# A change to a kernel

A Trainium2 kernel in raw Bass. Each change is traced through the code before it is run; then its result is given, and at the end why.

## The inputs

The reference program's inputs, by name, type and shape:

~~~text
x: float32 [1, 1024, 128]
ctx_1024: float32 [1, 6404, 128]
g_xattn: float32 [1]
g_ffn: float32 [1]
L0_xattn_Wq: float32 [128, 128]
L0_xattn_Wkv: float32 [16, 128]
L0_xattn_Wc: float32 [128, 128]
L0_ffn_rW1: float32 [128, 512]
L0_ffn_rb1: float32 [512]
L0_ffn_rW2: float32 [512, 512]
L0_ffn_rb2: float32 [512]
L0_ffn_rW3: float32 [512, 8]
L0_ffn_rb3: float32 [8]
L0_ffn_eW1: float32 [8, 128, 512]
L0_ffn_eb1: float32 [8, 512]
L0_ffn_eW2: float32 [8, 512, 128]
L0_ffn_eb2: float32 [8, 128]
~~~

## The kernel

This version passes the check below. Parts that the changes do not touch are left out, as marked.

~~~python
from contextlib import ExitStack
import concourse.bass as bass
from concourse import mybir
F32 = mybir.dt.float32
F32R = mybir.dt.float32r
BF16 = mybir.dt.bfloat16
U32 = mybir.dt.uint32
ALU = mybir.AluOpType
ACT = mybir.ActivationFunctionType
AX = mybir.AxisListType
P = 128
D = 128
TOK = 1024
NT = TOK // P
M = 6404
PAIRS = M // 2
NKV = -(-PAIRS // P)
TAIL = PAIRS - (NKV - 1) * P
H, DH = 16, 8
HALF = 512
NL = TOK // HALF
SCALE = 1.0 / (DH ** 0.5)
EPS = 1e-5
HID = 4 * D
KH = HID // P
E, TOPK = 8, 2
CAP = int(TOK / E * 1.25)
SLOTS = E * CAP
NS = SLOTS // P
NG, GH = 4, 4
RS = 32
W = 256
NQ = TOK // W
# ... lines 34 to 36 left out
CH_ENDS = [2 * -(-PAIRS * (c + 1) // (2 * NCH)) for c in range(NCH)]
# ... lines 38 to 40 left out
NKG = -(-PAIRS // HALF)
# ... lines 42 to 46 left out
def program(nc, x, ctx_mem, g_xattn, g_ffn, Wq, Wkv, Wc, rW1, rb1, rW2, rb2, rW3, rb3, eW1, eb1, eW2, eb2, out):
# ... lines 48 to 51 left out
    with ExitStack() as stack:
        def sb(name, shape, dt=F32):
            return stack.enter_context(nc.sbuf_tensor(name, shape, dt))
        def sem(name):
            return stack.enter_context(nc.semaphore(name))
        ps = stack.enter_context(nc.psum_tensor("ps", [P, 8 * HALF], F32))
        def bank(b, n=1):
            return ps[:, b * HALF:(b + n) * HALF]
        ident = sb("ident", [P, P])
        ones = sb("ones", [P, P])
        below = sb("below", [P, P])
        x_sb = sb("x_sb", [P, NT, D])
        consts = sb("consts", [P, HALF])
# ... lines 65 to 71 stand in the diff
        var_eps = sb("var_eps", [P, NT])
        rstd = sb("rstd", [P, NT])
        minus_half = sb("minus_half", [P, NT])
# ... lines 75 to 81 stand in the diff
        ew2_sb = sb("ew2_sb", [P, E, KH, D])
        iota_i = sb("iota_i", [P, P], mybir.dt.int32)
        iota1 = sb("iota1", [P, P])
        thr = sb("thr", [P, NS])
        attention = ExitStack()
        def sba(name, shape, dt=F32):
            return attention.enter_context(nc.sbuf_tensor(name, shape, dt))
        kv_nat = sba("kv_nat", [P, NKV, 2, D])
        shared = sba("shared", [P, 4 * PAIRS], F32R)
        kvt_hi = (shared[:, 0:PAIRS], shared[:, PAIRS:2 * PAIRS])
        kvt_lo = (shared[:, 2 * PAIRS:3 * PAIRS], shared[:, 3 * PAIRS:4 * PAIRS])
# ... lines 93 to 95 left out
        bias_nat = sba("bias_nat", [E * KH + 2 * KH + E, P])
# ... lines 97 to 99 left out
        q_rows = sba("q_rows", [P, NG, TOK], F32R)
        with ExitStack() as early:
            gain = early.enter_context(nc.sbuf_tensor("gain", [P, 3, CHUNK], F32))
            q_nat = early.enter_context(nc.sbuf_tensor("q_nat", [P, NT, D], F32))
            sel_hi = early.enter_context(nc.sbuf_tensor("sel_hi", [P, H, RS], F32R))
            sel_lo = early.enter_context(nc.sbuf_tensor("sel_lo", [P, H, RS], F32R))
            pick_p = early.enter_context(nc.sbuf_tensor("pick_p", [P, NT, P], BF16))
        k_blk = sba("k_blk", [P, GH, TOK], F32R)
        q_hi = sba("q_hi", [P, TOK], F32R)
        q_lo = sba("q_lo", [P, TOK], F32R)
# ... lines 110 to 125 left out
        id_row = sba("id_row", [P, TOK])
        own = sba("own", [P, P])
        not_earlier = sba("not_earlier", [P, P])
        junk = sba("junk", [P, TOK], BF16)
# ... lines 130 to 157 left out
        nm_hi = shared[0:H, 0:TOK]
        nm_lo = shared[0:H, TOK:2 * TOK]
        kd_a = shared[:, 2 * TOK:2 * TOK + HALF]
# ... lines 161 to 163 left out
        m_all = (kv_flat[:, 0:PAIRS], kv_flat[:, PAIRS:2 * PAIRS])
        probs = [s[:, 0:GH * W].rearrange("p (j l) -> p j l", j=GH)
                 for s in (kv_flat, kv_flat[:, GH * W:], kv_flat[:, 20 * W:], id_row)]
        av = kv_flat[:, 8 * W:16 * W].rearrange("p (a g l) -> p a g l", a=2, g=NG)
        mem = kv_flat[:, 16 * W:16 * W + TOK].rearrange("p (t d) -> p t d", t=NT)
        memT = kv_flat[:, 16 * W + TOK:16 * W + 2 * TOK]
        k_dense = kv_flat[:, 0:TOK]
# ... lines 171 to 176 stand in the diff
        attention.close()
        routed = sb("routed", [P, NS, D])
        dT = sb("dT", [P, SLOTS])
# ... lines 180 to 186 stand in the diff
        m8 = sb("m8", [P, NT, 8])
        i8 = sb("i8", [P, NT, 8], U32)
        i8f = sb("i8f", [P, TOPK, NT])
        e8 = sb("e8", [P, NT, 8])
# ... lines 191 to 205 left out
        tok1_i = sb("tok1_i", [P, TOK], mybir.dt.int32)
        tok1_row = sb("tok1_row", [P, TOK])
# ... lines 208 to 222 left out
        xn_rows = nc.dram_tensor("xn_rows", [TOK, D], F32)
# ... lines 224 to 227 left out
        s_x = [sem(f"x_loaded{half}") for half in range(NL)]; s_kv = [sem(f"kv_loaded{j}") for j in range(6)]
        s_small = sem("small_loaded"); s_wql = sem("wq_loaded"); s_w = sem("weights_loaded")
        s_const = sem("pool_consts");
        s_cT = sem("consts_transposed"); s_cs = sem("consts_copied")
        s_ve = sem("variance_ready"); s_rstd = sem("rstd_ready"); s_xn = sem("xn_ready")
        s_xT = sem("xn_transposed"); s_xTs = sem("xnT_copied"); s_qp = sem("q_projected")
        s_qhi = sem("q_hi_ready"); s_qlo = sem("q_lo_ready")
        s_kvT = sem("kv_transposed"); s_khi = sem("kvt_hi_ready"); s_klo = sem("kvt_lo_ready")
        s_sc = sem("scores_ready"); s_scd = sem("score_gains_product"); s_rl = sem("gains_ready"); s_qn = sem("q_nat_ready"); s_pair = [sem("pair0_gathered"), sem("pair1_gathered")]; s_kd = sem("pairs_differenced"); s_qnp = sem("q_nat_product"); s_dots = sem("pair_products_ready"); s_kz = sem("key_blocks_zeroed"); s_scu = sem("scores_used"); s_idx = sem("idx_ready")
        s_diag = sem("diag_ready"); s_row = sem("id_row_product"); s_rowc = sem("id_row_copied")
        s_q4 = sem("q_rows_product"); s_qa = sem("q_rows_ready"); s_cr = sem("best_chunk_ready"); s_mst = [sem(f"m_rows_stored{i}") for i in range(SEARCHED)]; s_ch = [sem("chunk0_gathered"), sem("chunk1_gathered")]; s_own = sem("own_row_ready"); s_at = sem("winning_pair_ready"); s_dot = sem("dot_ready"); s_hits = sem("hits_ready")
        s_first = sem("first_ready"); s_slot = sem("slots_product"); s_pk = sem("picks_ready")
        s_rows = sem("rows_product"); s_count = sem("row_count_ready"); s_idxc = sem("row_list_ready")
        s_mem = [sem(f"mem_gathered{j}") for j in range(4)]
        s_mT = sem("mem_transposed"); s_mTs = sem("memT_copied"); s_mkv = sem("mkv_product")
        s_ka = sem("keys_rounded"); s_kb = sem("key_blocks01_ready"); s_kdn = sem("keys_dense"); s_kb_act = sem("key_block2_ready"); s_kb_pool = sem("key_block3_ready"); s_kdd = sem("key_differences_dense"); s_kdb_act = sem("key_difference_block2"); s_kdb_pool = sem("key_difference_block3"); s_vp = sem("values_product"); s_vx = sem("weighted_values_ready"); s_md = sem("memT_differences"); s_kdp = sem("key_differences_product"); s_kda = sem("key_differences_rounded"); s_kdb = sem("key_difference_blocks"); s_p1d = sem("rises_product"); s_p1r = sem("rises_ready")
        s_p1 = sem("logits_for_max_ready"); s_p1u = sem("logits_for_max_used")
        s_nmrow = [sem(f"minus_max_row{L}") for L in range(NQ)]
        s_lg = sem("logits_ready"); s_ex = sem("probs_ready"); s_avd = sem("av_done"); s_avc = sem("av_copied")
        s_avT = sem("av_transposed"); s_att = sem("att_ready"); s_attT = sem("att_transposed"); s_attTs = sem("attT_copied")
# ... lines 248 to 253 stand in the diff
        s_xst = sem("xn_rows_stored"); s_pb = sem("place_picks_ready"); s_iw = sem("info_weights_ready"); s_pw = sem("weight_picks_ready"); s_inw = sem("info_weights_product"); s_in = sem("info_product")
        s_tokr = sem("slot_rows_ready"); s_rt = [sem(f"routed_gathered{t}") for t in range(NS)]
        s_dT = sem("routed_transposed"); s_dTs = sem("dT_copied")
        s_e1 = sem("expert_hidden_products"); s_e1s = sem("expert_hidden_ready")
        s_e2 = sem("expert_out_products"); s_e2s = sem("expert_out_ready")
        s_eT = sem("expert_out_turned"); s_eh = sem("expert_rows_rounded"); s_eo = sem("expert_rows_ready")
        s_cmb = sem("combined"); s_acc = sem("rows_added"); s_fin = sem("out_rows_ready"); s_out = sem("out_stored")
        block = stack.enter_context(nc.Block())
# ... lines 262 to 266 left out
        def item_of(e, k):
            return KH * e + k + turned_for[e].stop
        def item_of_turn(t):
            e = next(e for e in range(E) if t in turned_for[e])
            return KH * e + t
# ... lines 272 to 299 left out
        def weighed_at(T, u):
            b = 3 if T == 3 else 2
            return range(u - b, u) if u and u % b == 0 and u <= NQ * NG * T else range(0)
        def rises_before(T, m):
            return sum(by_rise(T, k) for k in range(m))
        def max_turns(T):
            jobs = max_jobs(T)
            return [jobs.index((TQ * (q + 1) - 1, None)) + 1 for q in range(NQ)]
        def jobs_at(T, step):
            first, last = opening_of(T), (NQ - 1) * NG * T - 2
# ... lines 310 to 316 stand in the diff
                eng.reg_load(reg, n_rows[0:1, 0:1])
                n = eng.snap(reg, min_val=1, max_val=TOK)
                with eng.If(n <= 3 * P):
                    emit(3)
# ... lines 321 to 326 left out
        def _(sp):
            for half in range(NL):
                sp.dma_start(x_sb[:, 4 * half:4 * half + 4, :],
                             xf[half * HALF:(half + 1) * HALF, :].rearrange("(t p) d -> p t d", p=P)).then_inc(s_x[half], 16)
            for j in range(5):
                rows = kv_pairs[j * KV_PIECE * P:(j + 1) * KV_PIECE * P, :]
                sp.dma_start(kv_nat[:, j * KV_PIECE:(j + 1) * KV_PIECE].rearrange("p t two d -> p t (two d)"),
                             rows.rearrange("(t p) d -> p t d", p=P)).then_inc(s_kv[j], 16)
            sp.dma_start(kv_nat[0:TAIL, NKV - 1].rearrange("p two d -> p (two d)"),
                         kv_pairs[(NKV - 1) * P:PAIRS, :]).then_inc(s_kv[5], 16)
            for i in range(SEARCHED):
                for c in range(NCH):
                    sp.wait_ge(s_scu, i * NCH + c + 1)
                    sp.dma_start(m_rows[i].rearrange("(p c) k -> p c k", c=NCH)[:, c, :],
                                 m_all[i % 2][:, c * STEP:c * STEP + CHUNK]).then_inc(s_mst[i], 16)
            def minus_max_rows(T):
                for q, done in enumerate(max_turns(T)):
                    sp.wait_ge(s_p1u, done)
                    cols = slice(q * W, (q + 1) * W)
                    for r, src in ((3 * DH, nm_hi), (3 * DH + 1, nm_lo)):
# ... lines 347 to 354 stand in the diff
                    if q == 1:
                        sp.dma_start(ew2_sb[:], eW2.rearrange("e (k p) c -> p e k c", p=P)).then_inc(s_w, 16)
            by_count(sp, minus_max_rows)
            for half in range(NL):
                sp.wait_ge(s_xn, NT + 4 * (half + 1))
                sp.dma_start(xn_rows[half * HALF:(half + 1) * HALF, :].rearrange("(t p) d -> p t d", p=P),
                             xn[:, 4 * half:4 * half + 4, :]).then_inc(s_xst, 16)
            for c in range(NT // 2):
                sp.wait_ge(s_fin, 2 * c + 2)
                sp.dma_start(outf[2 * c * P:2 * (c + 1) * P, :].rearrange("(t p) d -> p t d", p=P),
                             fin[:, 2 * c:2 * c + 2, :]).then_inc(s_out, 16)
            sp.wait_ge(s_out, 16 * NT // 2)
        @block.gpsimd
        def _(pool):
# ... lines 369 to 380 left out
            for half in range(NL):
                pool.wait_ge(s_ve, half + 1)
                t = slice(4 * half, 4 * half + 4)
# ... lines 384 to 386 left out
            for j in range(6):
                pool.wait_ge(s_kv[j], 16)
                r, tiles = (P, slice(j * KV_PIECE, (j + 1) * KV_PIECE)) if j < 5 else (TAIL, slice(NKV - 1, NKV))
                pool.tensor_tensor(kv_nat[0:r, tiles, 1, :], kv_nat[0:r, tiles, 1, :], kv_nat[0:r, tiles, 0, :],
                                   ALU.subtract).then_inc(s_kd, 1)
# ... lines 392 to 405 left out
            for k, r in enumerate((DH, 2 * DH, 3 * DH, 3 * DH + 2)):
                link(pool.tensor_scalar(ge[:, 4 + k:5 + k], rr[:], float(r), None, ALU.is_ge))
            link(pool.tensor_tensor(k_low[:], ge[:, 5:6], ge[:, 6:7], ALU.subtract))
            link(pool.tensor_tensor(k_one[:], ge[:, 6:7], ge[:, 7:8], ALU.subtract))
# ... lines 410 to 432 left out
            def products_of(i):
                b2 = i % 2
                pool.wait_ge(s_pair[b2], 16 * (i // 2 + 1))
                link(pool.tensor_tensor(pair[:, b2, D:], pair[:, b2, D:], pair[:, b2, 0:D], ALU.subtract))
# ... lines 437 to 446 left out
            def own_row(i):
# ... lines 448 to 450 left out
                pool.tensor_tensor(own[:], id_row[:, i * P:(i + 1) * P], not_earlier[:], ALU.add).then_inc(s_own, 1)
# ... lines 452 to 482 left out
            def gather(T):
# ... lines 484 to 490 left out
                r = slice(3 * RS, 4 * RS)
# ... lines 492 to 494 left out
                for t in range(T):
                    c = slice(t * P, (t + 1) * P)
                    pool.wait_ge(s_kdn, t + 1)
                    pool.tensor_copy(k_blk[r, 3, c], k_dense[r, c]).then_inc(s_kb_pool, 1)
                    pool.wait_ge(s_kb_pool, t + 1)
# ... lines 500 to 505 stand in the diff
                t = slice(4 * half, 4 * half + 4)
                pool.tensor_tensor(rstd[:, t], var_eps[:, t], minus_half[:, t], ALU.pow).then_inc(s_rstd, 1)
            pool.wait_ge(s_x1, NT)
# ... lines 509 to 512 left out
            for k in range(TOPK):
                link(pool.tensor_scalar(tile_of[:, k * NT:(k + 1) * NT], tok1[:], tok1[:, 0:1], 1.0 / P,
                                        ALU.subtract, ALU.mult))
            link(pool.tensor_copy(iota1_b[:], iota1[:]))
            pool.sem_inc(s_tok, 1)
            link(pool.iota(tok1_i[:], pattern=[[1, TOK]], base=1, channel_multiplier=0))
            pool.tensor_copy(tok1_row[:], tok1_i[:]).then_inc(s_tok, 1)
            pool.wait_ge(s_xst, 16 * NL)
# ... lines 521 to 528 left out
        def _(act):
# ... lines 530 to 532 left out
            act.dma_start(bias_nat[0:E * KH, :], eb1.rearrange("e (k p) -> (e k) p", p=P)).then_inc(s_small, 16)
            act.dma_start(bias_nat[E * KH:E * KH + KH, :], rb1.rearrange("(k p) -> k p", p=P)).then_inc(s_small, 16)
            act.dma_start(bias_nat[E * KH + KH:E * KH + 2 * KH, :], rb2.rearrange("(k p) -> k p", p=P)).then_inc(s_small, 16)
# ... lines 536 to 538 left out
            act.dma_start(bias_nat[E * KH + 2 * KH:, :], eb2).then_inc(s_small, 16)
            act.wait_ge(s_cT, 1)
            act.copy(consts[:, 0:D], ps[:, 3 * HALF:3 * HALF + D]).then_inc(s_cs, 1)
            def round_kv(jobs):
                for k in jobs:
                    g, part = divmod(k, 2)
                    act.wait_ge(s_kvT, k + 1)
                    cols = slice(g * HALF, min((g + 1) * HALF, PAIRS))
                    act.copy(kvt_hi[part][:, cols], ps[:, (6 + part) * HALF:(6 + part) * HALF + cols.stop - cols.start]
                             ).then_inc(s_khi, 1)
            def copy_turned(half):
                act.wait_ge(s_xT, half + 1)
                act.copy(xnT[:, half * HALF:(half + 1) * HALF], bank(q_bank[half])).then_inc(s_xTs, 1)
            def round_q(half):
                act.wait_ge(s_qp, half + 1)
                act.copy(q_hi[:, half * HALF:(half + 1) * HALF], bank(q_bank[half])).then_inc(s_qhi, 1)
            def copy_q_nat(half):
                act.wait_ge(s_qnp, half + 1)
                act.copy(q_nat[:, 4 * half:4 * half + 4, :], bank(6).rearrange("p (t e) -> p t e", t=4)).then_inc(s_qn, 1)
# ... lines 558 to 562 left out
            def index_row(i):
                act.wait_ge(s_row, i + 1)
                act.copy(id_row[:, i * P:(i + 1) * P], ps[:, 6 * HALF:6 * HALF + P]).then_inc(s_rowc, 1)
            def side_jobs(i):
                g, half = (i - 1) // NL, (i - 1) % NL
                act.wait_ge(s_q4, i)
                act.copy(q_rows[:, g, half * HALF:(half + 1) * HALF], bank(7)).then_inc(s_qa, 1)
            for i in range(NT):
                for c, (start, end) in enumerate(CHUNKS):
# ... lines 572 to 578 left out
                    act.activation(gain[:, m % 3, 0:end - start], ps[:, b:b + end - start], ACT.Relu).then_inc(s_rl, 1)
# ... lines 580 to 589 left out
                if i == 0:
                    copy_q_nat(0)
                    act.wait_ge(s_cT, 2)
                    act.copy(consts[:, D:C_ROW + 10], ps[:, 7 * HALF + D:7 * HALF + C_ROW + 10]).then_inc(s_cs, 1)
                    act.wait_ge(s_cs, 2)
                    act.activation(gates[:], consts[:, C_ROW + E:C_ROW + E + 2], ACT.Tanh).then_inc(s_cs, 1)
                    act.wait_ge(s_const, 5)
                    act.copy(wk_rep[:, :, 0:3 * DH].rearrange("p j (r d) -> p j r d", r=3),
                             consts[:, C_WKV:C_WKV + DH].unsqueeze(1).unsqueeze(1).broadcast_to([P, GH, 3, DH])
                             ).then_inc(s_cs, 1)
                    head_dims = ident[:].rearrange("p (h d) -> p h d", h=H)
                    for r in (0, 2):
                        act.copy(sel_hi[:, :, r * DH:(r + 1) * DH], head_dims).then_inc(s_cs, 1)
                    act.copy(sel_lo[:, :, DH:2 * DH], head_dims).then_inc(s_cs, 1)
            side_jobs(NT)
# ... lines 605 to 616 stand in the diff
                               ACT.Identity, scale=0.0).then_inc(s_kz, 1)
                block2 = slice(2 * RS, 3 * RS)
                def key_block(t):
                    c = slice(t * P, (t + 1) * P)
                    act.wait_ge(s_kdn, t + 1)
                    act.copy(k_blk[block2, 2, c], k_dense[block2, c]).then_inc(s_kb_act, 1)
                act.wait_ge(s_kz, 1)
                for t in range(T + 1):
                    if t < T:
                        act.wait_ge(s_mT, t + 1)
                        act.copy(memT[:, t * P:(t + 1) * P], ps[:, (t % 2) * HALF:(t % 2) * HALF + P]).then_inc(s_mTs, 1)
                    if t:
# ... lines 629 to 632 left out
                        act.activation(k_a[:, (t - 1) % 2, :], ps[:, b * HALF:b * HALF + P], ACT.Identity,
                                       scale=k_sgn[:, 0:1], bias=k_one[:, 0:1]).then_inc(s_ka, 1)
# ... lines 635 to 641 left out
                act.copy(kd_blk[block2, 2, 0:T * P // 2], kd_dense[block2, 0:T * P // 2]).then_inc(s_kdb_act, 1)
                steps, n = NG * T, 0
                def rise_of(m):
                    if by_rise(T, m):
# ... lines 646 to 648 left out
                        act.activation(rise[:, m % 4, 0:w], ps[:, b:b + w], ACT.Relu).then_inc(s_p1r, 1)
                for m in jobs_at(T, -1):
                    rise_of(m)
                def copy_av(group):
                    q, g = divmod(group, NG)
                    act.wait_ge(s_avd, (group + 1) * T)
                    if q >= 2:
                        act.wait_ge(s_avT, TQ * (q - 1))
# ... lines 657 to 664 stand in the diff
                            act.copy(attT[:], ps[:, 7 * HALF:7 * HALF + P]).then_inc(s_attTs, 1)
                        take = jobs_at(T, (period - 1) * steps + s) if period <= NQ else ()
                        if period <= NQ:
                            u = (period - 1) * steps + s
                            if u >= len(probs):
                                act.wait_ge(s_avd, u - len(probs) + 1)
                            for b in range(GH // HB):
                                act.wait_ge(s_lg, n + 1)
                                act.activation(probs[u % len(probs)][:, b * HB:(b + 1) * HB, :], bank(logit_banks(T)[n % len(logit_banks(T))]), ACT.Exp,
                                               scale=SCALE).then_inc(s_ex, 1)
                                n += 1
                                for m in (take[(len(take) + 1) // 2:] if b else take[:(len(take) + 1) // 2]):
                                    rise_of(m)
                        u = (period - 1) * steps + s
                        if u and s % T == 0 and u // T <= NQ * NG:
# ... lines 680 to 693 stand in the diff
                hidden_rows(2, 1, k)
            act.wait_ge(s_m8, NL)
            act.activation(e8[:], below_top[:], ACT.Exp).then_inc(s_e8, 1)
            for e in range(E + 2):
                for t in (turned_for[e] if e < E else ()):
                    act.wait_ge(s_dT, t + 1)
                    b = (3 + item_of_turn(t) % 2) * HALF
                    act.copy(dT[:, t * P:(t + 1) * P], ps[:, b:b + P]).then_inc(s_dTs, 1)
                for k in (range(KH) if e < E else ()):
                    if k == 0 and e >= 2:
                        act.wait_ge(s_e2, e - 1)
                    act.wait_ge(s_e1, KH * e + k + 1)
                    b = 3 + item_of(e, k) % 2
                    act.activation(hh[:, e % 2, k, :], ps[:, b * HALF:b * HALF + CAP], ACT.Relu,
                                   bias=consts[:, C_B + KH * e + k:C_B + KH * e + k + 1]).then_inc(s_e1s, 1)
                if e >= 2 and e - 2 in groups:
                    act.wait_ge(s_iw, 1)
                    act.wait_ge(s_eT, groups.index(e - 2) + 1)
                    for n, t in enumerate(done_with[e - 2]):
# ... lines 713 to 715 left out
        def _(dve):
# ... lines 717 to 721 left out
            def normalise(src, tiles, phase):
                dve.wait_ge(s_rstd, phase)
                for i in tiles:
                    dve.tensor_scalar(xn[:, i, :], src[:, i, :], mv[:, i, 0:1], rstd[:, i:i + 1],
                                      ALU.subtract, ALU.mult).then_inc(s_xn, 1)
            link(dve.memset(best[:], LOWEST))
            for half in range(NL):
# ... lines 729 to 737 left out
                t = slice(4 * half, 4 * half + 4)
                dve.tensor_scalar(var_eps[:, t], mv[:, t, 1], EPS, None, ALU.add).then_inc(s_ve, 1)
            normalise(x_sb, range(4), 1)
            def kvt_lows(jobs):
                for k in jobs:
                    g, part = divmod(k, 2)
                    dve.wait_ge(s_khi, k + 1)
                    cols = slice(g * HALF, min((g + 1) * HALF, PAIRS))
                    dve.tensor_tensor(kvt_lo[part][:, cols], ps[:, (6 + part) * HALF:(6 + part) * HALF + cols.stop - cols.start],
                                      kvt_hi[part][:, cols], ALU.subtract).then_inc(s_klo, 1)
            def low_q(half):
                dve.wait_ge(s_qhi, half + 1)
                cols = slice(half * HALF, (half + 1) * HALF)
                dve.tensor_tensor(q_lo[:, cols], bank(q_bank[half]), q_hi[:, cols], ALU.subtract).then_inc(s_qlo, 1)
# ... lines 752 to 757 left out
            def hits_of(i):
                if i:
# ... lines 760 to 762 left out
                    dve.tensor_scalar(junk[:, P:P + i * P], id_row[:, 0:i * P], idxf[:, i:i + 1], 0.0, ALU.is_equal,
# ... lines 764 to 777 left out
            for i in range(NT):
# ... lines 779 to 815 left out
                else:
                    link(dve.max(best8[:, b2, 1, :], best[:, b2, 2, :]))
                    dve.max_index(at8[:, b2, 1, :], best8[:, b2, 1, :], m_all[b2][:, MID:PAIRS]).then_inc(s_idx, 1)
# ... lines 819 to 821 left out
                    link(dve.scalar_tensor_tensor(out=apart[:], in0=at8[:, b2, 1, 0:1], scalar=float(MID),
                                                  in1=at8[:, b2, 0, 0:1], op0=ALU.add, op1=ALU.subtract))
# ... lines 824 to 828 left out
            link(dve.tensor_tensor(pair[:, b2, D:], pair[:, b2, D:], pair[:, b2, 0:D], ALU.subtract))
# ... lines 830 to 837 left out
            link(dve.tensor_scalar(junk[:, P:P + i * P], id_row[:, 0:i * P], idxf[:, i:i + 1], 0.0, ALU.is_equal,
                                   ALU.add, accum_out=hits_a[:, i:i + 1]))
            dve.wait_ge(s_rowc, NT)
            link(dve.tensor_tensor(own[:], id_row[:, i * P:(i + 1) * P], not_earlier[:], ALU.add))
# ... lines 842 to 847 left out
            link(dve.tensor_tensor(idx_b[:, 1, :], idxf[:], idx_b[:, 0, :], ALU.subtract))
# ... lines 849 to 869 left out
            dve.tensor_scalar(pad[:], row_c[:, 2, :], -1.0, 1.0, ALU.mult, ALU.add).then_inc(s_dve, 1)
            link(dve.tensor_tensor(row_s[:], row_c[:, 0, :], row_c[:, 1, :], ALU.add))
            link(dve.scalar_tensor_tensor(out=row_f[:], in0=pad[:], scalar=id_row[:, 0:1], in1=row_s[:],
# ... lines 873 to 878 stand in the diff
                    n[0] += 1
                    ins.then_inc(s_dveb, 1)
                    dve.wait_ge(s_dveb, n[0])
                for t in range(T):
# ... lines 883 to 885 left out
                    dve.tensor_scalar(junk[:], id_row[:], row_f[:, t:t + 1], 0.0, ALU.is_equal, ALU.add,
# ... lines 887 to 891 left out
                for t in range(T):
                    if t == T - 1:
                        dve.wait_ge(s_mTs, T)
                        dve.tensor_tensor(memT_d[:, 0:hk], memT[:, hk:2 * hk], memT[:, 0:hk], ALU.subtract
                                          ).then_inc(s_md, 1)
                    dve.wait_ge(s_ka, t + 1)
                    c, b = slice(t * P, (t + 1) * P), (2 + t % 2) * HALF
# ... lines 899 to 902 left out
                    for j in range(2):
                        r = slice(RS * j, RS * (j + 1))
# ... lines 905 to 914 left out
                for j in range(2):
                    r = slice(RS * j, RS * (j + 1))
# ... lines 917 to 920 left out
                def max_job(m):
                    i, unit = jobs[m]
                    dve.wait_ge(s_p1, m + 1)
                    if unit is not None and by_rise(T, m):
                        dve.wait_ge(s_p1r, rises_before(T, m) + 1)
                        g, j0, j1 = unit
                        for j in range(j0, j1):
                            b, k = job_bank(T, m) * HALF + (j - j0) * hk, slice((j - j0) * hk, (j - j0 + 1) * hk)
# ... lines 929 to 933 left out
                    elif unit is not None:
                        g, j0, j1 = unit
                        b = job_bank(T, m) * HALF
                        sc, to = ps[:, b:b + T * P], mx[:, i, NG * j0 + g:NG * j0 + g + 1]
                        dve.tensor_reduce(to, sc, AX.X, ALU.max).then_inc(s_p1u, 1)
                    else:
                        c = slice(i * P, (i + 1) * P)
                        mt = ps[0:H, job_bank(T, m) * HALF:job_bank(T, m) * HALF + P]
                        link(dve.tensor_scalar(nm_hi[:, c], mt, -1.0, None, ALU.mult))
                        dve.scalar_tensor_tensor(out=nm_lo[:, c], in0=mt, scalar=-1.0, in1=nm_hi[:, c].bitcast(F32),
                                                 op0=ALU.mult, op1=ALU.subtract).then_inc(s_p1u, 1)
                for m in jobs_at(T, -1):
                    max_job(m)
                for period in range(1, NQ + 2):
                    for s in range(steps):
                        if period >= 2 and s >= 2 and s % 2 == 0 and (s - 2) // 4 < TQ:
                            i = TQ * (period - 2) + (s - 2) // 4
                            if (s - 2) % 4 == 0:
                                dve.wait_ge(s_avT, i + 1)
                                a = bank(7).rearrange("p (h d) -> p h d", h=H)
# ... lines 954 to 957 left out
                            else:
# ... lines 959 to 964 left out
                                link(dve.bn_aggr(mv[:, i, :], stats[:, i, :]))
                                if i % 4 == 3:
                                    t = slice(i - 3, i + 1)
# ... lines 968 to 977 stand in the diff
                t = slice(4 * half, 4 * half + 4)
                dve.wait_ge(s_rp, half + 1)
                for k in range(HB):
# ... lines 981 to 984 left out
                link(dve.tensor_tensor(r8[:, t, :], logits,
                                       consts[:, C_ROW:C_ROW + E].unsqueeze(1).broadcast_to([P, 4, E]), ALU.add))
# ... lines 987 to 990 left out
                dve.tensor_tensor(below_top[:, t, :], m8[:, t, :], m8[:, t, 0:1].broadcast_to([P, 4, 8]), ALU.subtract
# ... lines 992 to 1065 left out
            for e in range(E + 2):
# ... lines 1067 to 1073 left out
                if e >= 2 and e - 2 in groups:
                    rows_done += len(done_with[e - 2])
                    dve.wait_ge(s_eh, rows_done)
                    for k, t in enumerate(done_with[e - 2]):
                        dve.scalar_tensor_tensor(out=eo[:, t, 1, :], in0=ps[:, 6 * HALF + k * P:6 * HALF + (k + 1) * P],
                                                 scalar=info[:, 1, t:t + 1], in1=eo[:, t, 0, :].bitcast(F32),
                                                 op0=ALU.mult, op1=ALU.subtract).then_inc(s_eo, 1)
# ... lines 1081 to 1094 left out
        def _(pe):
# ... lines 1096 to 1099 left out
            def turn_kv(jobs):
                for k in jobs:
                    g, part = divmod(k, 2)
# ... lines 1103 to 1113 left out
            def turn_x(half):
# ... lines 1115 to 1118 left out
                last.then_inc(s_xT, 1)
            def project_q(half):
                pe.wait_ge(s_xTs, half + 1)
# ... lines 1122 to 1149 left out
            def keep_clock(b, n, some):
                for _ in range(n):
                    pe.matmul(bank(b), some[:], some[:].unsqueeze(1).broadcast_to([P, 4, P]), start=True, stop=True)
            def index_row(i):
# ... lines 1154 to 1156 left out
                else:
                    pe.wait_ge(s_qn, NL)
                pe.matmul(ps[:, 6 * HALF:6 * HALF + P], ones[:], diag[:], start=True, stop=True).then_inc(s_row, 1)
            def side_jobs(i):
                g, half = (i - 1) // NL, (i - 1) % NL
                heads, cols = slice(GH * g, GH * (g + 1)), slice(half * HALF, (half + 1) * HALF)
# ... lines 1163 to 1166 left out
                pe.matmul(bank(7), sel_hi[:, heads, :].rearrange("p j r -> p (j r)"), q_hi[:, cols], start=True, stop=False)
                pe.matmul(bank(7), sel_lo[:, heads, :].rearrange("p j r -> p (j r)"), q_lo[:, cols], start=False, stop=True
                          ).then_inc(s_q4, 1)
            for i in range(NT):
                q_h, q_l = q_hi[:, i * P:(i + 1) * P], q_lo[:, i * P:(i + 1) * P]
                for c, (start, end) in enumerate(CHUNKS):
# ... lines 1173 to 1181 left out
                    for part, done in ((1, s_scd), (0, s_sc)):
                        b = (2 * (m % 3) + part) * HALF
                        o = ps[:, b:b + end - start]
                        hi, lo = kvt_hi[part][:, start:end], kvt_lo[part][:, start:end]
                        pe.matmul(o, q_h, hi, start=True, stop=False)
                        pe.matmul(o, q_h, lo, start=False, stop=False)
                        pe.matmul(o, q_l, hi, start=False, stop=True).then_inc(done, 1)
# ... lines 1189 to 1215 left out
            keep_clock(3, 8, all_b)
            for i in range(NT):
                pe.wait_ge(s_pk, i + 1)
                last = pe.matmul(ps[:, 5 * HALF:5 * HALF + 3 * NT], pick_p[:, i, :],
# ... lines 1220 to 1239 stand in the diff
                    last = pe.transpose(ps[:, (4 + half) * HALF + t * P:(4 + half) * HALF + (t + 1) * P],
                                        xn[:, 4 * half + t, :], ident[:])
                last.then_inc(s_xT, 1)
            def attention_pe(T):
# ... lines 1244 to 1260 left out
                for k in range(T):
                    bv = 4 * HALF + k * DH
                    last = pe.matmul(ps[:, bv:bv + DH], memT[:, k * P:(k + 1) * P], consts[:, C_WKV + DH:C_WKV + 2 * DH],
# ... lines 1264 to 1288 left out
                def max_job(m):
# ... lines 1290 to 1302 left out
                    if by_rise(T, m):
                        for b, keys, done in ((job_bank(T, m) + 1, kd_blk, s_p1d), (job_bank(T, m), k_blk, s_p1)):
                            o = ps[:, b * HALF:b * HALF + hu * hk].rearrange("p (j k) -> p j k", j=hu)
                            pe.matmul(o, q_rows[:, g, i * P:(i + 1) * P], keys[:, j0:j1, 0:hk], start=True, stop=True
                                      ).then_inc(done, 1)
# ... lines 1308 to 1317 left out
                for period in range(1, NQ + 2):
                    for s in range(steps):
                        take = jobs_at(T, (period - 1) * steps + s) if period <= NQ else ()
                        if period <= NQ:
                            q = period - 1
# ... lines 1323 to 1325 left out
                            if period == 1 and s == 0:
# ... lines 1327 to 1337 left out
                                    max_job(m)
                        u = (period - 1) * steps + s
                        for v in weighed_at(T, u):
# ... lines 1341 to 1347 stand in the diff
                        if period >= 2 and s >= 1 and (s - 1) // 4 < TQ:
                            i = TQ * (period - 2) + (s - 1) // 4
                            part = (s - 1) % 4
                            if part == 0:
                                pe.wait_ge(s_avc, NG * (period - 1))
                                if i:
                                    pe.wait_ge(s_x1, i)
                                for g in range(NG):
                                    last = pe.transpose(ps[:, b7 + g * P:b7 + (g + 1) * P],
                                                        av[:, period % 2, g, (i % TQ) * P:(i % TQ + 1) * P], ident[:])
                                last.then_inc(s_avT, 1)
                            elif part == 1:
                                pe.wait_ge(s_att, i + 1)
                                pe.transpose(ps[:, b7:b7 + P], att[:], ident[:]).then_inc(s_attT, 1)
                            elif part == 2:
                                pe.wait_ge(s_attTs, i + 1)
# ... lines 1364 to 1377 stand in the diff
                    last = pe.matmul(ps[RS * c:RS * (c + 1), (4 + half) * HALF:(5 + half) * HALF], rw3_sb[:, c, :],
                                     h2[:, c, half * HALF:(half + 1) * HALF], start=True, stop=True,
                                     skip_group_check=True)
                last.then_inc(s_rp, 1)
            def router_logits(half):
                pe.wait_ge(s_fold, 1)
                for i in range(4 * half, 4 * half + 4):
                    if i % 2 == 0:
                        pe.wait_ge(s_rps, i // 2 + 1)
                    o = (6 + half) * HALF + (i % 4) * E
# ... lines 1388 to 1397 stand in the diff
            keep_clock(0, 10, iota1_b)
            pe.wait_ge(s_mask, 1)
            pe.matmul(ps[:, 5 * HALF:5 * HALF + NT * E], below[:], counts[0][:, 4:, :].rearrange("p t e -> p (t e)"),
# ... lines 1401 to 1411 left out
            def slot_free(item):
                if item >= 2:
                    before = item - 2
                    e = next(e for e in range(E) if before < KH * (e + 1) + turned_for[e].stop)
                    first = KH * e + turned_for[e].start
# ... lines 1417 to 1428 left out
            for e in range(E + 3):
# ... lines 1430 to 1435 left out
                for k in range(KH):
# ... lines 1437 to 1442 left out
                    if 1 <= e <= E:
                        pe.wait_ge(s_e1s, KH * (e - 1) + k + 1)
                        if e >= 2 and k == 0:
                            pe.wait_ge(s_e2s, e - 1)
                        last = pe.matmul(ps[:, 5 * HALF:5 * HALF + CAP], ew2_sb[:, e - 1, k, :], hh[:, (e - 1) % 2, k, :],
                                         start=(k == 0), stop=(k == KH - 1))
                        if k == KH - 1:
# ... lines 1450 to 1454 left out
                if e >= 2 and e - 2 in groups:
# ... lines 1456 to 1460 left out
                    for n, t in enumerate(done_with[e - 2]):
                        last = pe.transpose(ps[:, 6 * HALF + n * P:6 * HALF + (n + 1) * P], eoT[:, t * P:(t + 1) * P], ident[:])
                    last.then_inc(s_eT, 1)
                if e >= 3 and e - 3 in groups:
                    pe.wait_ge(s_eo, rows_done)
                    for t in done_with[e - 3]:
                        for i in range(NT):
                            c = combine_at(i)
                            last = pe.matmul(ps[:, c:c + 2 * D], get[:, t, i * P:(i + 1) * P],
# ... lines 1470 to 1490 left out
~~~

## The check

Each version is built for the chip and then run in the instruction-level simulator with its race detector on. The run must end, and the outputs must be finite and agree with the reference within bounds. A version can fail by a data race, a semaphore race, a deadlock, NaN or inf, wrong values, a read of memory that it has not written, or a refusal by the build. The simulator fills memory that was never written with NaN and refuses most reads of bytes that still belong to an earlier tile.

## Change 1, to the kernel above

~~~diff
--- before.py
+++ after.py
@@ -65,7 +65,10 @@
         C_WQ, C_WC, C_WKV, C_B, C_ROW = 0, 128, 256, 272, 320
         gates = sb("gates", [P, 2])
         xn = sb("xn", [P, NT, D])
-        xnT = sb("xnT", [P, TOK])
+        with ExitStack() as queries:
+            xnT = queries.enter_context(nc.sbuf_tensor("xnT", [P, TOK], F32))
+        xn_hi = sb("xn_hi", [P, HALF], F32R)
+        xn_lo = sb("xn_lo", [P, HALF], F32R)
         x1 = sb("x1", [P, NT, D])
         stats = sb("stats", [P, NT, 6])
         mv = sb("mv", [P, NT, 2])
@@ -75,7 +78,9 @@
         iota8 = sb("iota8", [P, E])
         iota8_i = sb("iota8_i", [P, E], mybir.dt.int32)
         rw1_sb = sb("rw1_sb", [P, HID])
-        rw2_sb = sb("rw2_sb", [P, KH, HID])
+        with ExitStack() as loaded:
+            rw2_sb = loaded.enter_context(nc.sbuf_tensor("rw2_sb", [P, KH, HID], F32))
+        rw2_lo = sb("rw2_lo", [P, KH * HID], F32R)
         rw3_sb = sb("rw3_sb", [P, KH, RS])
         fold = sb("fold", [P, E])
         ew1_sb = sb("ew1_sb", [P, E, HID])
@@ -171,6 +176,9 @@
         kd_dense = kv_flat[:, TOK:TOK + HALF]
         memT_d = kv_flat[:, 16 * W + 2 * TOK:16 * W + 2 * TOK + HALF]
         rise = kv_flat[:, 16 * W:16 * W + 4 * HALF].rearrange("p (b k) -> p b k", b=4)
+        rw1_hi, rw1_lo = q_hi[:, 0:HID], q_lo[:, 0:HID]
+        rw2_hi = shared[:, PAIRS * 2 + HALF:PAIRS * 2 + HALF + KH * HID]
+        h1_f = id_row[:].rearrange("p (b l) -> p b l", b=2)
         rden = sba("rden", [P, H])
         att = sba("att", [P, D])
         attT = sba("attT", [P, P])
@@ -180,7 +188,8 @@
         hh = sb("hh", [P, 2, KH, CAP])
         eoT = sb("eoT", [P, SLOTS])
         with ExitStack() as hidden:
-            h1 = hidden.enter_context(nc.sbuf_tensor("h1", [P, KH, TOK], F32))
+            h1_hi = hidden.enter_context(nc.sbuf_tensor("h1_hi", [P, KH, HALF], F32R))
+            h1_lo = hidden.enter_context(nc.sbuf_tensor("h1_lo", [P, KH, HALF], F32R))
             h2 = hidden.enter_context(nc.sbuf_tensor("h2", [P, KH, TOK], F32))
         get = sb("get", [P, NS, TOK], F32R)
         r8 = sb("r8", [P, NT, E])
@@ -248,6 +257,8 @@
         s_wc = sem("projected"); s_x1 = sem("x1_ready")
         s_dve = sem("dve_step"); s_dveb = sem("dve_attention_step"); s_pool = sem("pool_step")
         s_h1 = sem("h1_products"); s_h1s = sem("h1_ready"); s_h2 = sem("h2_products"); s_h2s = sem("h2_ready")
+        s_rwl = sem("router_weights_loaded"); s_rwh = sem("router_weights_rounded"); s_rws = sem("router_weights_split")
+        s_xl = sem("xn_low_ready"); s_h1f = sem("h1_unrounded"); s_h1l = sem("h1_low_ready")
         s_rz = sem("router_columns_zeroed"); s_rp = sem("router_chunk_products"); s_rps = sem("router_chunks_copied"); s_fold = sem("fold_ready")
         s_r = sem("router_logits"); s_m8 = sem("router_sorted"); s_e8 = sem("router_exp")
         s_mask = sem("mask_ready"); s_pos = sem("positions_ready"); s_tok = sem("token_numbers_ready")
@@ -310,7 +321,13 @@
             def upto(x):
                 return first + -(-(len(max_jobs(T)) - first) * min(x + 1, last) // last)
             return range(0 if step < 0 else upto(step - 1), upto(step))
-        HIDDEN_AT = {0: [(1, 0)], 1: [(1, 1), (1, 2)], 2: [(1, 3)], 4: [(2, 0)], 6: [(2, 1)], 8: [(2, 2)]}
+        HI, LO = 0, 1
+        HIDDEN_AT = {0: [(1, 0, HI)], 1: [(1, 0, LO), (1, 1, HI), (1, 1, LO), (1, 2, HI), (1, 2, LO)],
+                     2: [(1, 3, HI), (1, 3, LO)], 4: [(2, 0, HI), (2, 0, LO)], 6: [(2, 1, HI), (2, 1, LO)],
+                     8: [(2, 2, HI), (2, 2, LO)]}
+        SECOND_HALF = ((0, HI), (1, HI), (0, LO), (1, LO), (2, HI), (2, LO), (3, HI), (3, LO))
+        def rows_at(s):
+            return [(layer, k) for layer, k, part in HIDDEN_AT.get(s, ()) if part == LO]
         def by_count(eng, emit):
             with eng.register("rows_" + str(eng.engine).split(".")[-1]) as reg:
                 eng.wait_ge(s_count, 1)
@@ -347,8 +364,8 @@
                         sp.dma_start(q_rows[r:P:RS, :, cols].bitcast(F32), src[:, cols].bitcast(F32)
                                      ).then_inc(s_nmrow[q], 16)
                     if q == 0:
-                        sp.dma_start(rw1_sb[:], rW1).then_inc(s_w, 16)
-                        sp.dma_start(rw2_sb[:], rW2.rearrange("(k p) n -> p k n", p=P)).then_inc(s_w, 16)
+                        sp.dma_start(rw1_sb[:], rW1).then_inc(s_rwl, 16)
+                        sp.dma_start(rw2_sb[:], rW2.rearrange("(k p) n -> p k n", p=P)).then_inc(s_rwl, 16)
                         sp.wait_ge(s_rz, 1)
                         sp.dma_start(rw3_sb[:, :, 0:E], rW3.rearrange("(k p) n -> p k n", p=P)).then_inc(s_w, 16)
                         sp.dma_start(ew1_sb[:], eW1.rearrange("e c h -> c e h")).then_inc(s_w, 16)
@@ -500,6 +517,14 @@
                 pool.wait_ge(s_kdd, 1)
                 pool.tensor_copy(kd_blk[r, 3, 0:T * P // 2], kd_dense[r, 0:T * P // 2]).then_inc(s_kdb_pool, 1)
                 pool.wait_ge(s_kdb_pool, 1)
+                pool.wait_ge(s_rwl, 16 * 2)
+                for k in range(KH + 1):
+                    raw, hi, lo = ((rw1_sb[:], rw1_hi, rw1_lo) if k == 0 else
+                                   (rw2_sb[:, k - 1, :], rw2_hi[:, (k - 1) * HID:k * HID], rw2_lo[:, (k - 1) * HID:k * HID]))
+                    pool.tensor_copy(hi, raw).then_inc(s_rwh, 1)
+                    pool.wait_ge(s_rwh, k + 1)
+                    pool.tensor_tensor(lo, raw, hi.bitcast(F32), ALU.subtract).then_inc(s_rws, 1)
+                pool.wait_ge(s_rws, KH + 1)
             by_count(pool, gather)
             for half in range(NL):
                 pool.wait_ge(s_ve, NL + half + 1)
@@ -605,12 +630,11 @@
             index_row(NT - 2)
             index_row(NT - 1)
             def hidden_rows(layer, half, k):
-                src, done, to, c = ((s_h1, s_h1s, h1, C_B + E * KH) if layer == 1 else
-                                    (s_h2, s_h2s, h2, C_B + E * KH + KH))
+                src, done, to, c = ((s_h1, s_h1s, h1_hi[:, k, :], C_B + E * KH) if layer == 1 else
+                                    (s_h2, s_h2s, h2[:, k, half * HALF:(half + 1) * HALF], C_B + E * KH + KH))
                 n = KH * half + k
                 act.wait_ge(src, n + 1)
-                act.activation(to[:, k, half * HALF:(half + 1) * HALF], bank(n % 4), ACT.Relu,
-                               bias=consts[:, c + k:c + k + 1]).then_inc(done, 1)
+                act.activation(to, bank(n % 4), ACT.Relu, bias=consts[:, c + k:c + k + 1]).then_inc(done, 1)
             def attention_act(T):
                 act.wait_ge(s_rows, 1)
                 act.activation(k_blk[:, :, 0:T * P], id_row[:, 0:T * P].unsqueeze(1).broadcast_to([P, GH, T * P]),
@@ -657,8 +681,8 @@
                     act.copy(av[:, q % 2, g, :], ps[:, 6 * HALF:6 * HALF + W]).then_inc(s_avc, 1)
                 for period in range(1, NQ + 2):
                     for s in range(steps):
-                        if period == NQ + 1 and s - 1 in HIDDEN_AT and s != 3:
-                            for layer, k in HIDDEN_AT[s - 1]:
+                        if period == NQ + 1 and s != 3:
+                            for layer, k in rows_at(s - 1):
                                 hidden_rows(layer, 0, k)
                         if period >= 2 and s >= 3 and (s - 3) % 4 == 0 and (s - 3) // 4 < TQ:
                             act.wait_ge(s_attT, TQ * (period - 2) + (s - 3) // 4 + 1)
@@ -680,14 +704,14 @@
                             copy_av(u // T - 1)
                         if period == NQ + 1 and s == 0:
                             act.wait_ge(s_xT, NL + 1)
-                            act.copy(xnT[:, 0:HALF], bank(4)).then_inc(s_xTs, 1)
+                            act.copy(xn_hi[:], bank(4)).then_inc(s_xTs, 1)
                         if period == NQ + 1 and s == 3:
-                            for layer, k in HIDDEN_AT[s - 1]:
+                            for layer, k in rows_at(s - 1):
                                 hidden_rows(layer, 0, k)
             by_count(act, attention_act)
+            act.wait_ge(s_xT, NL + 2)
+            act.copy(xn_hi[:], bank(5)).then_inc(s_xTs, 1)
             hidden_rows(2, 0, 3)
-            act.wait_ge(s_xT, NL + 2)
-            act.copy(xnT[:, HALF:], bank(5)).then_inc(s_xTs, 1)
             for k in range(KH):
                 hidden_rows(1, 1, k)
             for k in range(KH):
@@ -873,6 +897,20 @@
                                           op0=ALU.mult, op1=ALU.add))
             link(dve.tensor_copy(row_u[:], row_f[:]))
             dve.sem_inc(s_idxc, 1)
+            def low_xn(half):
+                dve.wait_ge(s_xTs, NL + half + 1)
+                dve.tensor_tensor(xn_lo[:], bank(4 + half), xn_hi[:], ALU.subtract).then_inc(s_xl, 1)
+            def low_rows(half, k):
+                m = KH * half + k
+                dve.wait_ge(s_h1s, m + 1)
+                if m >= 2:
+                    dve.wait_ge(s_h1l, m - 1)
+                c = C_B + E * KH + k
+                dve.tensor_scalar(h1_f[:, m % 2, :], bank(m % 4), consts[:, c:c + 1], 0.0, ALU.add, ALU.max
+                                  ).then_inc(s_h1f, 1)
+                dve.wait_ge(s_h1f, m + 1)
+                dve.tensor_tensor(h1_lo[:, k, :], h1_f[:, m % 2, :], h1_hi[:, k, :].bitcast(F32), ALU.subtract
+                                  ).then_inc(s_h1l, 1)
             def attention_dve(T):
                 n = [0]
                 def link(ins):
@@ -968,10 +1006,19 @@
                                     dve.tensor_scalar(var_eps[:, t], mv[:, t, 1], EPS, None, ALU.add).then_inc(s_ve, 1)
                         if period == NQ and s == 1:
                             normalise(x1, range(4), NL + 1)
+                        if period == NQ + 1 and s == 0:
+                            low_xn(0)
+                        if period == NQ + 1:
+                            for layer, k in rows_at(s - 1):
+                                if layer == 1:
+                                    low_rows(0, k)
                         for m in (jobs_at(T, (period - 1) * steps + s) if period <= NQ else ()):
                             max_job(m)
             by_count(dve, attention_dve)
             normalise(x1, range(4, NT), NL + 2)
+            low_xn(1)
+            for k in range(KH):
+                low_rows(1, k)
             dve.tensor_reduce(fold[:], ident[:].rearrange("p (c r) -> p r c", c=KH)[:, 0:E, :], AX.X, ALU.add
                               ).then_inc(s_fold, 1)
             for half in range(NL):
@@ -1220,20 +1267,33 @@
                                  pick_t[:, i].rearrange("p k t -> p (k t)"), start=(i == 0), stop=(i == NT - 1))
             last.then_inc(s_rows, 1)
             keep_clock(3, 10, all_b)
-            def hidden_products(layer, half, k):
+            def hidden_products(layer, half, k, part):
                 n = KH * half + k
-                cols = slice(half * HALF, (half + 1) * HALF)
+                o = bank(n % 4)
                 if layer == 1:
-                    if half:
-                        pe.wait_ge(s_h2s, n - 3)
-                    pe.matmul(bank(n % 4), rw1_sb[:, k * P:(k + 1) * P], xnT[:, cols], start=True, stop=True
-                              ).then_inc(s_h1, 1)
+                    w = slice(k * P, (k + 1) * P)
+                    if part == HI:
+                        if half:
+                            pe.wait_ge(s_h2s, n - 3)
+                        pe.matmul(o, rw1_hi[:, w], xn_hi[:], start=True, stop=False)
+                        pe.matmul(o, rw1_lo[:, w], xn_hi[:], start=False, stop=False)
+                    else:
+                        pe.wait_ge(s_xl, half + 1)
+                        pe.matmul(o, rw1_hi[:, w], xn_lo[:], start=False, stop=True).then_inc(s_h1, 1)
                     return
-                pe.wait_ge(s_h1s, KH * (half + 1))
-                for c in range(KH):
-                    last = pe.matmul(bank(n % 4), rw2_sb[:, c, k * P:(k + 1) * P], h1[:, c, cols],
-                                     start=(c == 0), stop=(c == KH - 1))
-                last.then_inc(s_h2, 1)
+                if part == HI:
+                    pe.wait_ge(s_h1s, KH * (half + 1))
+                    pe.wait_ge(s_h1f, n + 1)
+                    for c in range(KH):
+                        w = slice(c * HID + k * P, c * HID + (k + 1) * P)
+                        pe.matmul(o, rw2_hi[:, w], h1_hi[:, c, :], start=(c == 0), stop=False)
+                        pe.matmul(o, rw2_lo[:, w], h1_hi[:, c, :], start=False, stop=False)
+                else:
+                    pe.wait_ge(s_h1l, KH * (half + 1))
+                    for c in range(KH):
+                        w = slice(c * HID + k * P, c * HID + (k + 1) * P)
+                        last = pe.matmul(o, rw2_hi[:, w], h1_lo[:, c, :], start=False, stop=(c == KH - 1))
+                    last.then_inc(s_h2, 1)
             def turn_xn(half):
                 pe.wait_ge(s_xn, NT + 4 * (half + 1))
                 for t in range(4):
@@ -1341,7 +1401,8 @@
                             weigh(v)
                         if period == NQ + 1 and s == 0:
                             turn_xn(0)
-                            pe.wait_ge(s_w, 16 * 5)
+                            pe.wait_ge(s_w, 16 * 3)
+                            pe.wait_ge(s_rws, KH + 1)
                             pe.wait_ge(s_p1u, len(jobs))
                             pe.wait_ge(s_nmrow[NQ - 1], 32)
                             pe.wait_ge(s_xTs, NL + 1)
@@ -1364,14 +1425,15 @@
                                 pe.matmul(ps[:, b7:b7 + D], attT[:], consts[:, C_WC:C_WC + D], start=True, stop=True
                                           ).then_inc(s_wc, 1)
                         if period == NQ + 1:
-                            for layer, k in HIDDEN_AT.get(s, ()):
-                                hidden_products(layer, 0, k)
+                            for layer, k, part in HIDDEN_AT.get(s, ()):
+                                hidden_products(layer, 0, k, part)
             by_count(pe, attention_pe)
-            hidden_products(2, 0, 3)
+            hidden_products(2, 0, 3, HI)
             turn_xn(1)
+            hidden_products(2, 0, 3, LO)
             pe.wait_ge(s_xTs, NL + 2)
-            for k in range(KH):
-                hidden_products(1, 1, k)
+            for k, part in SECOND_HALF:
+                hidden_products(1, 1, k, part)
             def router_chunks(half):
                 pe.wait_ge(s_h2s, KH * (half + 1))
                 for c in range(KH):
@@ -1388,10 +1450,10 @@
                     pe.matmul(ps[:, o:o + E], router_parts[:, i * P:(i + 1) * P], fold[:], start=True, stop=True
                               ).then_inc(s_r, 1)
             router_chunks(0)
-            hidden_products(2, 1, 0)
-            router_logits(0)
-            for k in range(1, KH):
-                hidden_products(2, 1, k)
+            for step, (k, part) in enumerate(SECOND_HALF):
+                hidden_products(2, 1, k, part)
+                if step == 2:
+                    router_logits(0)
             router_chunks(1)
             router_logits(1)
             pe.wait_ge(s_tok, 1)
~~~

### Trace

1. Hunks in order.
   - Allocation: `xnT` in a closed stack, then `xn_hi`, `xn_lo`; `rw2_sb` in a closed stack, then `rw2_lo`.
   - Views inside the attention region: `rw1_hi/lo` on `q_hi/q_lo`, `rw2_hi` on `shared`, `h1_f` on `id_row`.
   - `h1` becomes `h1_hi`, `h1_lo`, each [P, 4, 512].
   - New semaphores `s_rwl, s_rwh, s_rws, s_xl, s_h1f, s_h1l`; `HIDDEN_AT` gains a part, plus `SECOND_HALF` and `rows_at`.
   - SP: the rw1/rw2 loads count on `s_rwl`. Pool: splits the router weights.
   - ACT: `hidden_rows` targets, `xn_hi` copies, and a reorder after attention.
   - DVE: `low_xn`, `low_rows`.
   - PE: three-product hidden layers on banks 0 to 3, the `s_w` wait goes from 5 to 3 loads, `router_logits(0)` after step 2 of the second layer.

2. Do `xn_hi`, `xn_lo` damage `xnT`? 1024 fp32 = 4096 bytes, and 2 x 2048 fill exactly that. ACT writes `xn_hi` after `act.wait_ge(s_xT, NL + 1)`. PE reaches that increment after its query projections, and matmuls complete in program order. The reuse is ordered.

3. `rw2_lo` lies on `rw2_sb`: 4*512*4 = 8192 bytes both. Pool computes `lo = raw - hi` in place, same address per element, after `pool.wait_ge(s_rwh, k + 1)`. Slice k-1 of `raw` equals slice k-1 of `lo`, so no later raw slice is lost. `rw1_lo` is on `q_lo`, whose printed readers precede the row count.

4. Semaphore totals: `s_rwl` gets 2 x 16 and Pool waits for 32, the full sum. `s_w` keeps rw3, ew1, ew2 = 48, and PE waits 16 * 3. PE then waits `s_rws` for 5, which Pool reaches at k = 4.

5. First half of the hidden layers. At period NQ+1, s=0, PE turns x into bank 4, ACT rounds it, DVE waits `s_xTs` NL+1 and subtracts. PE at s=1 waits `s_xl` 1, then stops group 0. ACT and DVE at s=2 take k = 0, 1, 2. Bank k is read by ACT, then by DVE after `s_h1s` m+1. For m=2 DVE waits `s_h1l` 1 before reusing `h1_f` slot 0. At s=3 ACT does its attention copy before row 3; `att` for it comes from DVE at s=2. PE at s=4 waits `s_h1s` 4 and `s_h1f` 1 before overwriting bank 0. No cycle appears.

6. Does `h1_f` overwrite live probabilities, since `id_row` is `probs[3]`? For T=4 the last weigh is at u=64, s=0 of the last period, before PE's first hidden matmul. DVE's first write waits on `s_h1s`, which follows that matmul. For T=3, u=48 is a multiple of 3, with the same result.

7. Second half. PE issues (2,0,3,HI), `turn_xn(1)`, (2,0,3,LO). ACT overwrites `xn_hi` after `s_xT` NL+2, later than all first-half reads of `xn_hi`. `hidden_rows(1,1,0)` waits for `s_h1` 5, after the last read of the first half's `h1_hi` and `h1_lo`. Bank reuse in layer 1 waits `s_h2s` n-3: 1, 2, 3, 4 for k = 0..3. These close.

8. Which bytes does `rw2_hi` share with buffers allocated after `attention.close()`? Offsets are per partition from the attention base, which follows `thr`.
   - Attention: `kv_nat` 26*2*128*4 = 26624, so `shared` starts at 26624. `rw2_hi` is elements 6404+512 = 6916 to 8964, bytes 26624+27664 = 54288 to 62480.
   - Later: CAP = 160, SLOTS = 1280, NS = 10. `routed` 5120, `dT` 5120, `hh` 2*4*160*4 = 5120, `eoT` 5120: sum 20480.
   - `h1_hi` 20480 to 28672, `h1_lo` to 36864, `h2` to 53248. These stay clear of `rw2_hi`.
   - With `hidden` closed, `get` starts at 20480 and takes 10*1024*4 = 40960, ending at 61440.
   - `r8` 61440 to 61696, `m8` to 61952, `i8` to 62208, `i8f` to 62272, `e8` to 62528.
   So `get`, `r8`, `m8`, `i8`, `i8f` and part of `e8` cover `rw2_hi`.

9. Is `r8` written only after the last read of `rw2_hi`? `r8[:, 0:4]` covers bytes 61440 to 61568. That is `rw2_hi` element (61440-54288)/4 = 1788 to 1819. With c=3 starting at 1536, these are columns 252 to 283: the end of k=1 and the first 28 of k=2. `m8[:, 0:4]` at 61696 covers elements 1852 to 1883, columns 316 to 347, again k=2.

10. The PE order in the second layer is (0,HI), (1,HI), (0,LO), `router_logits(0)`, (1,LO), (2,HI), (2,LO), (3,HI), (3,LO). (2,HI) at c=3 reads `w = slice(1792, 1920)` of `rw2_hi`, and so does (2,LO). (1,LO) reads up to 1792, including 1788 to 1791.

11. The DVE for half 0 waits `s_rp` 1, copies chunks and writes `link(dve.tensor_tensor(r8[:, t, :], logits, ...))`, then `m8` and `below_top`. Its operand comes from `router_logits(0)`; the exact wait on `s_r` lies in left-out lines 981 to 984. Four of the eight `s_r` increments exist then, and the other four come only after all layer-2 products. A half-0 wait would have to ask for the second half's logits to protect the weights, which the split by `half` does not suggest. PE does not wait for or on `r8` between the halves: its remaining waits are `s_h1l`, `s_h1s`, `s_h1f`. So DVE's write and PE's reads of the same SBUF bytes have no order.

12. Before the change the second-layer weights were in `rw2_sb`, outside the attention region, so `r8` written mid-layer touched nothing PE still read. `get` is built from routing results of both halves; its write lines are left out. `rw2_lo` keeps its own bytes and is safe.

13. Ranking: the overlap of `r8` and `m8` with `rw2_hi` is certain by the byte sums, and the unordered pair occurs in every run. If the clobber lands first, weights for k=2 also become wrong. The race detector should meet the unordered access before the output comparison. Left-out users of `shared` are the remaining uncertainty. The forecast is a data race.

Verdict before the run: it fails with a data race (chance of passing: 12 in 100).

### Result

The version read memory that it had not written, or went out of bounds.

~~~text
RuntimeError: Attempt to read data for sbuf tensor shared (id: 35) accessed memory that's potentially conflicting with
  - r8 (line 54, 
~~~

## Trying a fix

Steps 8 to 11 found it: the refused read of `shared` is PE's read of `rw2_hi`, over which `r8` has been written; the message is cut after `line 54,`. The view must end by byte 61440, and `h2` holds bytes up to 53248, so exactly 8192 remain.

~~~diff
--- before.py
+++ after.py
@@ -178,5 +178,5 @@
         rise = kv_flat[:, 16 * W:16 * W + 4 * HALF].rearrange("p (b k) -> p b k", b=4)
         rw1_hi, rw1_lo = q_hi[:, 0:HID], q_lo[:, 0:HID]
-        rw2_hi = shared[:, PAIRS * 2 + HALF:PAIRS * 2 + HALF + KH * HID]
+        rw2_hi = shared[:, 13 * HALF:13 * HALF + KH * HID]
         h1_f = id_row[:].rearrange("p (b l) -> p b l", b=2)
         rden = sba("rden", [P, H])
~~~

Elements 6656 to 8704 of `shared` are bytes 53248 to 61440: after `h2`, before `r8`, `m8` and `i8`, so routing half 0 beside layer 2 becomes harmless. Only `get` covers the view, and it likely needs both halves' routing. The risk is a left-out view of `shared` still live in elements 6656 to 6916, or a second fault hidden so far in the tight bank order. Allocation totals do not change. Chance of passing: 80 in 100.

The patched version passed the check.

The run confirms that moving the view cures the fault, on the simulator (a chip was not run). The printed part of the message names `shared` and `r8`, but neither the reader nor the view; that they are PE and `rw2_hi` follows from the byte sums, and the pass bears it out. No order is added, and neither the overlap of routing with layer 2 nor any part of the change is given up. "The view must end by byte 61440" is too strong: issuing `router_logits(0)` after the layer-2 products would also keep the weights, at the cost of that overlap. That `get` needs both halves' routing was a guess at left-out lines.

## Why change 1 failed

The check's text speaks of bytes that still belong to an earlier tile; the message shows a refusal of the same kind where the other tensor, `r8`, is a later one placed over bytes of `shared` that are still to be read. Before the change the layer-2 weights lay in `rw2_sb`, outside the attention region, so routing half 0 early overwrote nothing that PE still needed. A chip would be harmed whenever DVE's write lands before PE's read, since no printed wait holds it back.

The trace in hindsight. Steps 8 to 11 reach the real cause, and their byte sums recount correctly. Step 13 went wrong: "The race detector should meet the unordered access before the output comparison." It weighed the detector only against the output comparison and left out the check that refuses a read of bytes that now belong to another tile. Its clause "If the clobber lands first" is a true conditional, and the refusal indicates that this order occurred in the run.

The printed code pointed to that order: `router_logits(0)` is issued after the third of eight layer-2 steps, so DVE can write `r8` while five steps of matmuls remain.

Step 8 lists `e8` among the overlapping tensors, which is right, but `e8` is written after `act.wait_ge(s_m8, NL)`, so it is a weaker suspect than `r8`.

To carry over. When a change parks data in a view of a region that later tensors reuse, add up the view's byte range against every later tensor, and check whether one of them can be written before the view's last read. If that write can come first, this simulator may refuse the read as another tensor's bytes, ahead of any race report.
